# A change to a kernel

A Trainium2 kernel in raw Bass. Each change is traced through the code before it is run; then its result is given, and at the end why.

## The inputs

From the reference program:

~~~python
kernel_name = 'mk_seq_preln_d2_jaxref_r8_2b5cf1'
~~~

The reference program's inputs, by name, type and shape:

~~~text
L0_attn_x: float32 [1, 2048, 128]
L0_attn_wq: float32 [128, 1024]
L0_attn_wk: float32 [128, 1024]
L0_attn_wv: float32 [128, 1024]
L0_attn_wo: float32 [1024, 128]
L0_attn_ws1: float32 [128, 32]
L0_attn_bs1: float32 [32]
L0_attn_ws2: float32 [32, 1]
L0_attn_bs2: float32 [1]
L0_ffn_q_proj_w: float32 [128, 128]
L0_ffn_router_w: float32 [48, 128]
L0_ffn_aux_keys: float32 [512, 128]
L0_ffn_aux_values: float32 [512, 128]
L0_ffn_reliability_mask: float32 [512]
L0_ffn_unc_w1: float32 [32, 128]
L0_ffn_unc_b1: float32 [32]
L0_ffn_unc_w2: float32 [1, 32]
L0_ffn_unc_b2: float32 [1]
L0_ffn_gate_w1: float32 []
L0_ffn_gate_bias: float32 []
L1_attn_Wq: float32 [128, 128]
L1_attn_bq: float32 [128]
L1_attn_Wk: float32 [128, 128]
L1_attn_bk: float32 [128]
L1_attn_Wv: float32 [128, 128]
L1_attn_bv: float32 [128]
L1_attn_Wo: float32 [128, 128]
L1_attn_bo: float32 [128]
L1_ffn_alpha: float32 []
L1_ffn_w_gate: float32 [128, 8]
L1_ffn_b_gate: float32 [8]
L1_ffn_W1m: float32 [128, 512]
L1_ffn_b1m: float32 [512]
L1_ffn_W2m: float32 [512, 128]
L1_ffn_b2m: float32 [128]
L1_ffn_W1e: float32 [8, 128, 512]
L1_ffn_b1e: float32 [8, 512]
L1_ffn_W2e: float32 [8, 512, 128]
L1_ffn_b2e: float32 [8, 128]
~~~

## The kernel

This version passes the check below. Parts that the changes do not touch are left out, as marked.

~~~python
from contextlib import ExitStack
import numpy as np
import concourse.bass as bass
from concourse import mybir
F32 = mybir.dt.float32
BF16 = mybir.dt.bfloat16
F32R = mybir.dt.float32r
U32 = mybir.dt.uint32
ACT = mybir.ActivationFunctionType
ALU = mybir.AluOpType
AX_X = mybir.AxisListType.X
P = 128
N = 2048
D = 128
NT = N // P
BANK = 512
NC = N // BANK
TPB = BANK // P
EPS = 1e-5
# ... lines 20 to 25 left out
H1, HD1 = 16, 8
PARTS = 2
QROWS = PARTS * PARTS * HD1
KROWS = QROWS + PARTS
HALFP = P // 2
VCOLS = 32
# ... lines 32 to 36 left out
def ln_block(nc, m, tag, loads=()):
    with ExitStack() as ctx:
        variance_steps = ctx.enter_context(nc.semaphore(f"{tag}_variance_steps"))
        std_ready = ctx.enter_context(nc.semaphore(f"{tag}_std_ready"))
        rstd_ready = ctx.enter_context(nc.semaphore(f"{tag}_rstd_ready"))
        xn_ready = ctx.enter_context(nc.semaphore(f"{tag}_xn_ready"))
        xn_pool_ready = ctx.enter_context(nc.semaphore(f"{tag}_xn_pool_ready"))
        turned = ctx.enter_context(nc.semaphore(f"{tag}_turned"))
# ... lines 45 to 50 stand in the diff
            for dst, src in loads:
                sp.dma_start(dst, src, allow_slow_non_contiguous=True).then_inc(loaded, 16)
            if loads:
# ... lines 54 to 88 stand in the diff
                for i in range(TPB):
                    t = TPB * c + i
                    mm = nc.tensor.transpose(m.psum[:, c, i * P:(i + 1) * P], m.xn[:, t * D:(t + 1) * D], m.ident[:, :])
                mm.then_inc(turned, 1)
def setup_block(nc, m, a):
    with ExitStack() as ctx:
        zeroed = ctx.enter_context(nc.semaphore("zeroed"))
        patterned = ctx.enter_context(nc.semaphore("patterned"))
        loaded = ctx.enter_context(nc.semaphore("loaded"))
        block = ctx.enter_context(nc.Block())
        @block.sync
        def _(sp):
            sp.dma_start(m.x[:, :].rearrange("p (t d) -> p t d", d=D),
# ... lines 102 to 105 left out
            sp.dma_start(m.bs2[:, :], a["L0_attn_bs2"].rearrange("(o c) -> o c", o=1).broadcast_to([P, 1])).then_inc(loaded, 16)
            sp.wait_ge(loaded, 5 * 16)
        @block.gpsimd
        def _(pool):
            nc.gpsimd.memset(m.ident[:, :], 0.0).then_inc(zeroed, 1)
# ... lines 111 to 113 left out
            nc.gpsimd.memset(m.ones[:, :], 1.0).then_inc(zeroed, 1)
            pool.wait_ge(zeroed, 5)
            nc.gpsimd.affine_select(out=m.ident[:, :], in_=m.ident[:, :], compare_op=ALU.not_equal, fill=1.0,
                                    base=0, pattern=[[-1, P]], channel_multiplier=1).then_inc(patterned, 1)
            nc.gpsimd.affine_select(out=m.identb[:, :], in_=m.identb[:, :], compare_op=ALU.not_equal, fill=1.0,
                                    base=0, pattern=[[-1, P]], channel_multiplier=1).then_inc(patterned, 1)
            for part in range(2):
                for g0 in (0, P // 2):
                    rows = slice(g0, g0 + P // 2)
                    pool.wait_ge(patterned, 2 + 2 * (2 * part + g0 // (P // 2)))
                    i, w = m.split_ident[rows, part, :], m.split_mask[rows, part, :]
                    nc.gpsimd.affine_select(out=i, in_=i, compare_op=ALU.not_equal, fill=1.0,
                                            base=part * P // 2, pattern=[[-1, P]], channel_multiplier=1).then_inc(patterned, 1)
                    nc.gpsimd.affine_select(out=w, in_=w, compare_op=ALU.is_ge, fill=MASKED,
                                            base=part * P // 2, pattern=[[-1, P]], channel_multiplier=1).then_inc(patterned, 1)
def attn0_block(nc, m, a, loads):
    SCALE = HD0 ** -0.5
    TW = 3 * P
    with ExitStack() as ctx:
        def sb(name, shape, dt=F32):
            return ctx.enter_context(nc.sbuf_tensor(name, shape, dt))
        def sem(name):
            return ctx.enter_context(nc.semaphore(name))
        w_cur = sb("w_cur", [P, 2, 3, P])
        wo_cur = sb("wo_cur", [P, 2, D])
        qs = sb("qs", [P, 2, N])
# ... lines 140 to 166 left out
        v_ready, v_saved = sem("v_ready"), sem("v_saved")
# ... lines 168 to 175 left out
        block = ctx.enter_context(nc.Block())
# ... lines 177 to 188 left out
        def _(sp):
# ... lines 190 to 199 left out
            for r in range(0, LAST):
                for b in range(2):
                    sp.wait_ge(v_ready, r * 2 * NC + (b + 1) * NC)
# ... lines 203 to 208 left out
        def _(pe):
            nc.tensor.matmul(m.psum[0:UH, J_B, 0:1], m.ws1[:, :], m.xnT[:, 0:1], start=True, stop=True).then_inc(score_hidden, 1)
# ... lines 211 to 217 left out
            def project(b, c, what, bank):
                if what == "v":
# ... lines 220 to 223 left out
                    mm.then_inc(v_ready, 1)
# ... lines 225 to 230 left out
            def step(r, i, more=True):
                if i < ROUND or more:
# ... lines 233 to 239 left out
                    half = [slice(j * HD0, (j + 1) * HD0) for j in range(2)]
# ... lines 241 to 249 left out
                if job(i, more) and job(i, more)[1:] == (0, "q"):
                    q = job(i, more)[0]
                    pe.wait_ge(w_loaded[q % 2], (r + q // 2) * 48 + 48)
                    pe.wait_ge(v_saved, r * 2 * NC + q * NC)
# ... lines 254 to 264 left out
                if 0 <= w < ROUND or (w >= ROUND and more):
                    b, s = w // NT % 2, w % NT
                    if s == 0:
                        pe.wait_ge(v_saved, r * 2 * NC + (w // NT + 1) * NC)
# ... lines 269 to 278 left out
                if 0 <= w < ROUND:
# ... lines 280 to 283 left out
                    if w % TPB == 0:
                        pe.wait_ge(y_added, r * 2 * NC + w // TPB + 1)
                    nc.tensor.matmul(m.psum[:, Y_B, (w % TPB) * P:(w % TPB + 1) * P],
                                     oT[:, w % 4, :], wo_cur[:, b, :], start=True, stop=True).then_inc(wo_done, 1)
                if job(i, more):
# ... lines 289 to 291 left out
                    elif what == "q":
                        pe.wait_ge(v_saved, r * 2 * NC + q * NC + c)
# ... lines 294 to 300 left out
            for c in range(NC):
# ... lines 302 to 309 left out
                if c >= 1:
                    pe.wait_ge(v_saved, c)
# ... lines 312 to 320 left out
        def _(dve):
            dve.sem_inc(y_added, 1)
            nc.vector.tensor_scalar(ws2r[:, :], m.ones[0:UH, :], m.ws2[:, 0:1], None, ALU.mult).then_inc(ws2_spread, 1)
            nc.vector.tensor_copy(gtok[:, 0:G0], m.xnT[:, 0:G0]).then_inc(token_copied, 1)
            nc.vector.tensor_copy(gtok[:, G0:2 * G0], m.xnT[:, 0:G0]).then_inc(token_copied, 1)
            dve.wait_ge(score_ready, 1)
            nc.vector.tensor_scalar(gate_s[:, :], m.psum[:, Y_B, 0:1], m.bs2[:, 0:1], None, ALU.add).then_inc(score_saved, 1)
# ... lines 328 to 342 left out
            def save_keys(r, q, c, bank):
                dve.wait_ge(k_ready, r * 2 * NC + q * NC + c + 1)
                nc.vector.tensor_copy(kx[:, q % 2, TPB * c:TPB * (c + 1), 0:P],
                                      m.psum[:, bank, :].rearrange("p (t k) -> p t k", t=TPB)).then_inc(k_saved, 1)
            def save_values(r, q, c, bank):
                dve.wait_ge(v_ready, r * 2 * NC + q * NC + c + 1)
# ... lines 349 to 352 left out
                mm.then_inc(v_saved, 1)
            def step(r, i, more=True):
# ... lines 355 to 371 left out
                if 0 <= w < ROUND or (w >= ROUND and more):
                    dve.wait_ge(exp_ready, r * ROUND + w + 1)
                    nc.vector.reciprocal(rtotal[:, w % 4, :], total[:, w % 4, :]).then_inc(rtotal_ready, 1)
# ... lines 375 to 380 left out
                if i % TPB == TPB - 1 and i > LAG:
                    g = i // TPB - 1
                    dve.wait_ge(wo_done, r * ROUND + TPB * (g + 1))
                    dve.wait_ge(y_added, r * 2 * NC + g + 1)
                    xg = m.x[:, g % NC * BANK:(g % NC + 1) * BANK]
                    nc.vector.tensor_tensor(xg, xg, m.psum[:, Y_B, :], ALU.add).then_inc(y_added, 1)
# ... lines 387 to 399 left out
        def _(act):
            act.wait_ge(score_hidden, 1)
            nc.scalar.activation(gate_h[:, :], m.psum[0:UH, J_B, 0:1], ACT.Gelu, bias=m.bs1[:, 0:1]).then_inc(score_gelu, 1)
            def save_queries(r, q, c):
                act.wait_ge(q_ready, r * 2 * NC + q * NC + c + 1)
                nc.scalar.activation(qs[:, q % 2, c * BANK:(c + 1) * BANK], m.psum[:, J_B, :],
                                     ACT.Copy, scale=SCALE).then_inc(q_saved, 1)
            def step(r, i, more=True):
# ... lines 408 to 422 left out
                if 0 <= w < ROUND or (w >= ROUND and more):
                    act.wait_ge(o_ready, r * ROUND + w + 1)
                    nc.scalar.activation(oT[:, w % 4, :], m.psum[:, O_B, 0:P], ACT.Copy).then_inc(o_saved, 1)
# ... lines 426 to 432 left out
            for i in range(LAG, ROUND + LAG):
                step(LAST, i, more=False)
        @block.gpsimd
        def _(pool):
            nc.gpsimd.memset(gv[:, :, :], 0.0).then_inc(zeroed, 1)
            for j in range(2):
                other = slice((1 - j) * HD0, (2 - j) * HD0)
# ... lines 440 to 442 left out
            for p in range(0, PAIRS):
                for w in range(NT):
                    pool.wait_ge(rtotal_ready, p * NT + w + 1)
                    for cols, r in ((slice(0, 2 * P), slice(0, 2)), (slice(2 * P, 2 * WL), slice(2, 4))):
                        prw = pr[:, w % 4, cols].rearrange("p (j c) -> p j c", j=2)
                        rb = rtotal[:, w % 4, r].rearrange("p (j o) -> p j o", o=1).broadcast_to(list(prw.shape))
                        mm = nc.gpsimd.tensor_tensor(prw, prw, rb, ALU.mult)
                    mm.then_inc(probs_ready, 1)
def memory_block(nc, m, a):
    REPLACED = -3e38
    REL_ROW = P // 2
    with ExitStack() as ctx:
        def sb(name, shape, dt=F32):
            return ctx.enter_context(nc.sbuf_tensor(name, shape, dt))
        def sem(name):
            return ctx.enter_context(nc.semaphore(name))
        qyT = sb("qyT", [P, N])
        rqT = sb("rqT", [P, N])
        rkT = sb("rkT", [P, NKEY])
        h1T = sb("h1T", [UH, N])
# ... lines 463 to 477 left out
        edge_rows, sums_filled = sem("edge_rows"), sem("sums_filled")
# ... lines 479 to 488 left out
        block = ctx.enter_context(nc.Block())
        mv = m.moments[:, :].rearrange("p (t c) -> p t c", c=2)
        @block.tensor
        def _(pe):
            for c in range(NC):
                nc.tensor.matmul(m.psum[:, c, :], m.qpT[:, :], m.xnT[:, c * BANK:(c + 1) * BANK],
                                 start=True, stop=True).then_inc(qy_ready, 1)
            for c in range(NC):
                nc.tensor.matmul(m.psum[0:UH, 4 + c, :], m.uw1T[:, :], m.xnT[:, c * BANK:(c + 1) * BANK],
                                 start=True, stop=True).then_inc(h1_ready, 1)
            for c in range(NC):
                pe.wait_ge(qy_saved, c + 1)
                nc.tensor.matmul(m.psum[0:RD, c, :], m.rwT[:, :], qyT[:, c * BANK:(c + 1) * BANK],
# ... lines 502 to 508 left out
            for s in range(NT + 3):
# ... lines 510 to 514 left out
                if s == 1:
# ... lines 516 to 520 left out
                    nc.tensor.matmul(m.psum[:, 6, 0:1], m.ones[:, :], logvar_sum[:, :], start=True, stop=True).then_inc(total_ready, 1)
                t = s - 2
                if 0 <= t < NT:
# ... lines 524 to 526 left out
                    for i in range(NKEY // P):
                        mm = nc.tensor.transpose(m.psum[:, 2 + t % 2, i * P:(i + 1) * P], wt[:, t % 2, i * P:(i + 1) * P],
                                                 m.ident[:, :])
                    mm.then_inc(wT_ready, 1)
                t = s - 3
                if 0 <= t < NT:
# ... lines 533 to 537 left out
                    for i in range(NKEY // P):
                        mm = nc.tensor.matmul(m.psum[:, 6 + t % 2, 0:D], wT[:, t % 2, i * P:(i + 1) * P],
                                              m.av[:, i * D:(i + 1) * D], start=(i == 0), stop=(i == NKEY // P - 1))
                    mm.then_inc(agg_ready, 1)
        @block.sync
        def _(sp):
# ... lines 544 to 546 left out
        def _(pool):
# ... lines 548 to 552 left out
            nc.gpsimd.tensor_tensor(m.x[:, :], m.x[:, :], m.xn[:, :], ALU.add).then_inc(x_added, 1)
            for i, g0 in enumerate((0, HALFP)):
                edge = slice(g0 + QROWS, g0 + HALFP)
                if i:
                    pool.wait_ge(edge_rows, 2)
                else:
                    pool.wait_ge(x_added, 1)
                nc.gpsimd.memset(m.qf[edge, :, :].bitcast(F32), 0.0).then_inc(edge_rows, 1)
                pool.wait_ge(edge_rows, 2 * i + 1)
# ... lines 562 to 567 stand in the diff
                nc.vector.bn_stats(m.stats[:, t * 6:t * 6 + 6], m.xn[:, t * D:(t + 1) * D]).then_inc(stats_ready, 1)
            dve.wait_ge(stats_ready, NT)
            for t in range(NT):
                nc.vector.bn_aggr(m.moments[:, t * 2:t * 2 + 2], m.stats[:, t * 6:t * 6 + 6]).then_inc(var_ready, 1)
            dve.wait_ge(zeroed, 2)
            for c in range(NC + 1):
                dve.wait_ge(rq_ready, c + 1)
                if c < NC:
                    nc.vector.tensor_copy(rqT[0:RD, c * BANK:(c + 1) * BANK], m.psum[0:RD, c, :]).then_inc(rq_saved, 1)
                else:
                    nc.vector.tensor_scalar(rkT[0:RD, :], m.psum[0:RD, c, :], RD ** -0.5, None, ALU.mult).then_inc(rq_saved, 1)
            def gates():
                dve.wait_ge(total_ready, 1)
                nc.vector.tensor_scalar(norm[:, :], m.psum[:, 6, 0:1], 1.0 / N, 1e-6, ALU.mult, ALU.add).then_inc(gate_step, 1)
                dve.wait_ge(gate_step, 1)
                nc.vector.reciprocal(norm[:, :], norm[:, :]).then_inc(gate_step, 1)
                dve.wait_ge(gate_step, 2)
                nc.vector.tensor_scalar(logvar[:, :], logvar[:, :], norm[:, 0:1], 0.5, ALU.mult, ALU.mult).then_inc(gate_step, 1)
                dve.wait_ge(sigmoid_ready, 1)
                dve.wait_ge(gate_step, 3)
                nc.vector.scalar_tensor_tensor(gate[:, :], learned[:, :], 2.5, logvar[:, :], ALU.mult, ALU.add).then_inc(gate_step, 1)
                dve.wait_ge(gate_step, 4)
                nc.vector.tensor_scalar(gate[:, :], gate[:, :], 0.0, 5.0, ALU.max, ALU.min).then_inc(gate_step, 1)
            for s in range(NT + 4):
# ... lines 592 to 595 left out
                if 0 <= t < NT:
                    dve.wait_ge(wt_ready, t + 1)
                    nc.vector.reciprocal(coef[:, t:t + 1], wsum[:, t:t + 1]).then_inc(wsum_ready, 1)
                t = s - 1
                if 0 <= t < NT:
# ... lines 601 to 604 left out
                    nc.vector.scalar_tensor_tensor(wt[:, t % 2, :], sr[:, t % 2, :], REPLACED, ex[:, t % 2, :], ALU.is_equal,
                                                   ALU.mult, accum_out=wsum[:, t:t + 1]).then_inc(wt_ready, 1)
                if s < NT:
                    dve.wait_ge(best_ready, s + 1)
                    nc.vector.tensor_scalar(nbest[:, s:s + 1], best[:, s, 0:1], -1.0, None, ALU.mult).then_inc(nbest_ready, 1)
# ... lines 610 to 613 left out
                if 0 <= t < NT:
# ... lines 615 to 617 left out
                    nc.vector.tensor_scalar(coef[:, t:t + 1], coef[:, t:t + 1], gate[:, t:t + 1], None, ALU.mult).then_inc(coef_ready, 1)
                t = s - 4
                if 0 <= t < NT:
# ... lines 621 to 623 left out
                    xt = m.x[:, t * D:(t + 1) * D]
                    nc.vector.scalar_tensor_tensor(xt, m.psum[:, 6 + t % 2, 0:D], coef[:, t:t + 1], xt,
                                                   ALU.mult, ALU.add).then_inc(y_added, 1)
# ... lines 627 to 629 left out
        def _(act):
            for c in range(NC):
                act.wait_ge(qy_ready, c + 1)
                nc.scalar.activation(qyT[:, c * BANK:(c + 1) * BANK], m.psum[:, c, :], ACT.Copy).then_inc(qy_saved, 1)
            for c in range(NC):
                act.wait_ge(h1_ready, c + 1)
                nc.scalar.activation(h1T[:, c * BANK:(c + 1) * BANK], m.psum[0:UH, 4 + c, :], ACT.Gelu,
                                     bias=m.ub1[:, 0:1]).then_inc(h1_saved, 1)
            act.wait_ge(var_ready, NT)
            nc.scalar.activation(logvar[:, :], mv[:, :, 1], ACT.Ln, bias=m.ones[:, 0:1], accum_out=logvar_sum[:, :])\
                .then_inc(logvar_ready, 1)
            def save_scores(t):
# ... lines 642 to 644 left out
                nc.scalar.activation(sc[:, t % 4, :], m.psum[:, t % 2, :], ACT.Copy).then_inc(sc_saved, 1)
# ... lines 646 to 649 left out
            for s in range(NT + 1):
# ... lines 651 to 657 left out
                    nc.scalar.activation(gate[:, :], gate[:, :], ACT.Sigmoid, scale=m.gw[:, 0:1], bias=m.gb[:, 0:1])\
                        .then_inc(gate_ready, 1)
                t = s - 1
                if 0 <= t < NT:
                    act.wait_ge(wT_ready, t + 1)
                    if t >= 2:
                        act.wait_ge(agg_ready, t - 1)
# ... lines 665 to 670 stand in the diff
            return ctx.enter_context(nc.sbuf_tensor(name, shape, dt))
        def sem(name):
            return ctx.enter_context(nc.semaphore(name))
        wsw = sb("wsw", [P, 2, P])
# ... lines 675 to 686 stand in the diff
        @block.tensor
# ... lines 688 to 694 stand in the diff
                nc.tensor.matmul(m.psum[:, 2 * (u % 3), :], weights[i][:, :], rhs, start=True, stop=True)
                nc.tensor.matmul(m.psum[:, 2 * (u % 3) + 1, :], wsw[:, i, :], rhs, start=True, stop=True).then_inc(qk_ready, 1)
            for c in range(NC):
                if c >= 2:
                    pe.wait_ge(v_saved, c - 1)
                for i in range(TPB):
                    t = c * TPB + i
                    mm = nc.tensor.matmul(m.psum[:, 6 + c % 2, i * P:(i + 1) * P], m.xnT[:, t * P:(t + 1) * P], m.wvT[:, :],
                                          start=True, stop=True)
                mm.then_inc(v_ready, 1)
        @block.vector
        def _(dve):
            for i in range(2):
                src = weights[i][:, :].rearrange("p (f two) -> p f two", two=2)
                dst = wsw[:, i, :].rearrange("p (f two) -> p f two", two=2)
# ... lines 710 to 716 stand in the diff
                cols = slice(c * BANK, (c + 1) * BANK)
                nc.vector.scalar_tensor_tensor(direct[:, u % 2, :], m.psum[:, 2 * (u % 3), :], biases[i][:, 0:1],
                                               m.cos[:, cols], ALU.add, ALU.mult)
                nc.vector.scalar_tensor_tensor(partner[:, u % 2, :], m.psum[:, 2 * (u % 3) + 1, :], biases_sw[i][:, 0:1],
                                               m.sin[:, cols], ALU.add, ALU.mult).then_inc(partner_ready, 1)
                dve.wait_ge(partner_ready, u + 1)
# ... lines 723 to 743 stand in the diff
                                        ALU.subtract).then_inc(low_ready, 1)
# ... lines 745 to 755 stand in the diff
        def sb(name, shape, dt=F32):
            return ctx.enter_context(nc.sbuf_tensor(name, shape, dt))
        def sem(name):
            return ctx.enter_context(nc.semaphore(name))
        SLOTS = 2
        VB = 3
        qf, kf = m.qf, m.kf
        vx = sb("vx", [P, VB, NT, VCOLS])
        pb = sb("pb", [P, 3, NC, BANK])
        rowmax = sb("rowmax", [P, 2, NT, 2])
        nfull = sb("nfull", [P, NT])
        nparts = sb("nparts", [P, PARTS * NT], F32R)
        nT = sb("nT", [PARTS * NT, P], F32R)
        acc = sb("acc", [P, BANK])
        loaded = [sem(f"qk_loaded{b}") for b in range(2 * SLOTS)]
        vx_zeroed, vx_ready = sem("vx_zeroed"), sem("vx_ready")
# ... lines 772 to 776 left out
        block = ctx.enter_context(nc.Block())
        M_B, A_B = 0, 6
        MAXIMA = (0, 1, 2, 3)
        TURNING = (4, 5, 7)
        UNITS = NT * NC
        HALVES = 2 * NT
# ... lines 783 to 796 stand in the diff
            bank = ring[len(bank_of) % len(ring)]
            bank_of[use], freed_by[use] = bank, last_reader.get(bank, (rows_reduced, H1 * HALVES))
            last_reader[bank] = (reader, count)
        take(("max", 0), TURNING, nT_saved, 1)
        for s in range(STEPS):
            for c in range(NC):
                take((s, c), TURNING if s < STEPS - NT else TURNING + MAXIMA, exp_ready, s * NC + c + 1)
                if s % NT == NT - 2 and c == 1 and s // NT + 1 < H1:
                    take(("max", s // NT + 1), TURNING, nT_saved, s // NT + 2)
        @block.sync
        def _(sp):
            def load(h):
                g0, b = group(h), slot(h)
                hd = slice(h * HD1, (h + 1) * HD1)
                for j in range(PARTS):
                    part = slice(g0 + j * PARTS * HD1, g0 + (j + 1) * PARTS * HD1)
                    q = m.q_parts[j, hd, :].rearrange("(o d) n -> o d n", o=1).broadcast_to([PARTS, HD1, N])
                    sp.dma_start(qf[part, b, :].bitcast(F32), q).then_inc(loaded[h % 4], 16)
                    sp.dma_start(kf[part, b, :].bitcast(F32), m.k_parts[:, hd, :]).then_inc(loaded[h % 4], 16)
                if h >= 4:
                    sp.dma_start(qf[g0 + QROWS:g0 + KROWS, b, :].bitcast(F32),
                                 qf[g0 + KROWS:g0 + KROWS + PARTS, b, :].bitcast(F32)).then_inc(loaded[h % 4], 16)
            def max_rows(h):
                g0, b = group(h), slot(h)
                sp.wait_ge(nT_saved, h + 1)
                for j in range(PARTS):
                    sp.dma_start(qf[g0 + QROWS + j:g0 + QROWS + j + 1, b, :].bitcast(F32),
                                 nT[j * NT:(j + 1) * NT, :].bitcast(F32)).then_inc(max_rows_loaded, 16)
            def move_sums(h):
                sp.wait_ge(acc_saved, h + 1)
                for c in range(NC):
                    sp.dma_start(m.attT[h * HD1:(h + 1) * HD1, c * BANK:(c + 1) * BANK],
# ... lines 829 to 835 stand in the diff
            for h in range(H1 - 1):
                max_rows(h + 1)
                if h + 4 < H1:
                    sp.wait_ge(av_done, (h + 1) * NT)
                    load(h + 4)
                move_sums(h)
            move_sums(H1 - 1)
            sp.wait_ge(att_moved, H1 * MOVES)
        @block.tensor
        def _(pe):
# ... lines 846 to 852 stand in the diff
                mm = nc.tensor.matmul(m.psum[:, M_B + (u % 2) * 2 + n % 2, :], qf[g0:g0 + HALFP, b, t * P:(t + 1) * P],
                                      kf[g0:g0 + HALFP, b, c * BANK:(c + 1) * BANK], start=True, stop=True)
                if n % 2:
                    mm.then_inc(rows_ready, 1)
            def free_bank(use):
                if freed_by[use]:
# ... lines 859 to 861 left out
            def turn_max(g):
                bank = free_bank(("max", g))
                pe.wait_ge(nparts_ready, g + 1)
                nc.tensor.transpose(m.psum[0:PARTS * NT, bank, 0:P], nparts[:, :].bitcast(F32), m.ident[:, :]).then_inc(nT_ready, 1)
            def weigh(h, t):
                pe.wait_ge(exp_ready, h * UNITS + (t + 1) * NC)
                if t == 0:
                    if h >= 1:
                        pe.wait_ge(acc_saved, h)
                    pe.wait_ge(vx_ready, h + 1)
                for c in range(NC):
                    mm = nc.tensor.matmul(m.psum[c * VCOLS:(c + 1) * VCOLS, A_B, :], vx[:, h % VB, t, :], pb[:, (h * NT + t) % 3, c, :],
                                          start=(t == 0), stop=(t == NT - 1))
                mm.then_inc(av_done, 1)
            def step(s):
                h, t = s // NT, s % NT
                g0, b = group(h), slot(h)
                if t == 0:
                    pe.wait_ge(max_rows_loaded, (h + 1) * 32)
                def scores(c):
                    bank = free_bank((s, c))
                    nc.tensor.matmul(m.psum[:, bank, :], kf[g0:g0 + HALFP, b, t * P:(t + 1) * P],
                                     qf[g0:g0 + HALFP, b, c * BANK:(c + 1) * BANK], start=True, stop=True).then_inc(st_ready, 1)
                for c in range(NC):
                    n = UNITS + LEAD + s * NC + c
                    if c != 1:
                        scores(c)
                    if n < H1 * UNITS:
                        rows(n // UNITS, n % UNITS)
                    if c == 1:
                        scores(c)
                        if s >= 2:
# ... lines 894 to 907 stand in the diff
            weigh(H1 - 1, NT - 1)
        @block.vector
        def _(dve):
            def reduce_rows(v):
                g, u = v // HALVES, v % HALVES
                dve.wait_ge(rows_ready, v + 1)
# ... lines 914 to 926 left out
        def _(act):
            def save_turned(g):
# ... lines 929 to 931 left out
                nc.scalar.activation(nT[:, :], m.psum[0:PARTS * NT, bank_of[("max", g)], 0:P], ACT.Copy).then_inc(nT_saved, 1)
            def save_sums(h):
# ... lines 934 to 936 left out
                nc.scalar.activation(acc[:, :], m.psum[:, A_B, :], ACT.Copy).then_inc(acc_saved, 1)
# ... lines 938 to 951 left out
        @block.gpsimd
        def _(pool):
            nc.gpsimd.memset(vx[:, :, :, :], 0.0).then_inc(vx_zeroed, 1)
            pool.wait_ge(vx_zeroed, 1)
            nc.gpsimd.memset(vx[:, :, :, HD1:HD1 + 1], 1.0).then_inc(vx_zeroed, 1)
            pool.wait_ge(vx_zeroed, 2)
# ... lines 958 to 964 stand in the diff
                        pool.wait_ge(nT_ready, g)
                    nc.gpsimd.tensor_copy(nparts[:, 0:NT], nfull[:, :]).then_inc(nhigh_ready, 1)
                    pool.wait_ge(nhigh_ready, g + 1)
                    nc.gpsimd.tensor_tensor(nparts[:, NT:PARTS * NT], nfull[:, :], nparts[:, 0:NT].bitcast(F32),
                                            ALU.subtract).then_inc(nparts_ready, 1)
def output1_block(nc, m, a):
    with ExitStack() as ctx:
        def sem(name):
            return ctx.enter_context(nc.semaphore(name))
        attn = ctx.enter_context(nc.sbuf_tensor("attn", [P, N], F32))
        rsums = ctx.enter_context(nc.sbuf_tensor("rsums", [P, BANK], F32))
        biased, rsums_ready, spread, divided = sem("biased"), sem("rsums_ready"), sem("spread"), sem("divided")
        o_ready, x_added = sem("o1_ready"), sem("o1_added")
        block = ctx.enter_context(nc.Block())
        @block.gpsimd
        def _(pool):
            bo = m.bo[:, :].rearrange("p (o d) -> p o d", o=1).broadcast_to([P, NT, D])
            x = m.x[:, :].rearrange("p (t d) -> p t d", d=D)
            nc.gpsimd.tensor_tensor(x, x, bo, ALU.add).then_inc(biased, 1)
        @block.tensor
        def _(pe):
            pe.wait_ge(rsums_ready, 1)
            for c in range(NC):
                rows = slice(c * VCOLS, (c + 1) * VCOLS)
                nc.tensor.matmul(m.psum[:, c, :], m.heads[rows, :], rsums[rows, :], start=True, stop=True).then_inc(spread, 1)
            for c in range(NC):
                pe.wait_ge(divided, c + 1)
                for i in range(TPB):
                    t = c * TPB + i
# ... lines 994 to 997 left out
        def _(dve):
            nc.vector.reciprocal(rsums[:, :], m.sums[:, :]).then_inc(rsums_ready, 1)
            def divide(c):
                cols = slice(c * BANK, (c + 1) * BANK)
                dve.wait_ge(spread, c + 1)
                nc.vector.tensor_tensor(attn[:, cols], m.attT[:, cols], m.psum[:, c, :], ALU.mult).then_inc(divided, 1)
            def add(c):
                dve.wait_ge(o_ready, c + 1)
                xc = m.x[:, c * BANK:(c + 1) * BANK]
                nc.vector.tensor_tensor(xc, xc, m.psum[:, 4 + c, :], ALU.add).then_inc(x_added, 1)
# ... lines 1008 to 1010 left out
            for c in range(NC):
                add(c)
                if c + 2 < NC:
                    divide(c + 2)
def network(m, i, w1, w2, b1, b2):
    return [(m.w1[:, i, :], w1), (m.w2[:, i, :, :], w2.rearrange("(k p) d -> p k d", p=P)),
            (m.b1[:, i, :], b1.rearrange("(k p) -> p k", p=P)), (m.b2[:, i, :], b2.broadcast_to([P, D]))]
def experts_block(nc, m, a):
    K = NETS * HT
    with ExitStack() as ctx:
        def sb(name, shape, dt=F32):
            return ctx.enter_context(nc.sbuf_tensor(name, shape, dt))
        def sem(name):
            return ctx.enter_context(nc.semaphore(name))
        w1, w2, b1, b2 = m.w1, m.w2, m.b1, m.b2
        w2s = sb("w2s", [P, NETS, HT, D])
        b2s = sb("b2s", [P, D])
        hT = sb("hT", [P, K, BANK])
# ... lines 1029 to 1039 left out
        step, logits_ready, exp_done, cf_ready, coef_ready, cfb_saved = (sem("step"), sem("logits_ready"), sem("exp2_ready"),
# ... lines 1041 to 1045 left out
        block = ctx.enter_context(nc.Block())
        START = 2
        @block.sync
        def _(sp):
# ... lines 1050 to 1058 left out
        def _(dve):
            n = [0]
            def chain(ins):
                n[0] += 1
                ins.then_inc(step, 1)
                dve.wait_ge(step, n[0])
            dve.sem_inc(y_added, START)
            chain(nc.vector.tensor_reduce(mean[:, :], m.xnT[:, :], AX_X, ALU.add))
            nc.vector.tensor_scalar(mean[:, :], mean[:, :], 1.0 / N, None, ALU.mult).then_inc(cf_ready, 1)
            dve.wait_ge(logits_ready, 1)
            chain(nc.vector.tensor_tensor(lg[:, :], m.psum[0:1, 6, 0:NE], m.bg[:, :], ALU.add))
# ... lines 1070 to 1072 left out
            chain(nc.vector.reciprocal(psum_1[:, :], psum_1[:, :]))
            chain(nc.vector.tensor_scalar(pw[:, :], pw[:, :], psum_1[:, 0:1], None, ALU.mult))
            chain(nc.vector.max(top[:, :], pw[:, :]))
            nc.vector.max_index(chosen[:, :], top[:, :], pw[:, :]).then_inc(chosen_ready, 1)
            chain(nc.vector.tensor_tensor(nlg[:, :], top[:, 0:1], top[:, 1:2], ALU.add))
            chain(nc.vector.reciprocal(nlg[:, :], nlg[:, :]))
            chain(nc.vector.tensor_scalar(al[:, 1:2], al[:, 0:1], -1.0, 1.0, ALU.mult, ALU.add))
            chain(nc.vector.tensor_copy(cf[:, 0:1], al[:, 0:1]))
            nc.vector.tensor_scalar(cf[:, 1:3], top[:, 0:2], nlg[:, 0:1], al[:, 1:2], ALU.mult, ALU.mult).then_inc(cf_ready, 1)
# ... lines 1082 to 1084 left out
            for i in range(NETS):
                if i >= 1:
                    dve.wait_ge(expert_loaded[i - 1], 64)
                nc.vector.tensor_scalar(w2s[:, i, :, :], w2[:, i, :, :], cfb[:, i:i + 1], None, ALU.mult).then_inc(w2s_ready, 1)
            nc.vector.tensor_scalar(b2s[:, :], b2[:, 0, :], cfb[:, 0:1], None, ALU.mult).then_inc(b2_step, 1)
            for i in range(1, NETS):
                dve.wait_ge(b2_step, i)
                nc.vector.scalar_tensor_tensor(b2s[:, :], b2[:, i, :], cfb[:, i:i + 1], b2s[:, :], ALU.mult, ALU.add).then_inc(b2_step, 1)
            dve.wait_ge(b2_added, 1)
            dve.wait_ge(y_main_ready, 1)
            nc.vector.tensor_tensor(m.x[:, 0:BANK], m.x[:, 0:BANK], m.psum[:, 5, :], ALU.add).then_inc(y_main_added, 1)
            dve.wait_ge(y_main_added, 1)
            for c in range(0, NC):
                dve.wait_ge(y_ready, START + c + 1)
                xc = m.x[:, bass.ds(c * BANK, BANK)]
                nc.vector.tensor_tensor(xc, xc, m.psum[:, 4, :], ALU.add).then_inc(y_added, 1)
        @block.gpsimd
        def _(pool):
            pool.wait_ge(b2_step, NETS)
            x = m.x[:, :].rearrange("p (t d) -> p t d", d=D)
            nc.gpsimd.tensor_tensor(x, x, b2s[:, :].rearrange("p (o d) -> p o d", o=1).broadcast_to([P, NT, D]),
                                    ALU.add).then_inc(b2_added, 1)
        @block.scalar
        def _(act):
            act.sem_inc(h_saved, START)
            act.wait_ge(step, 3)
# ... lines 1111 to 1122 left out
        def _(pe):
            pe.sem_inc(h_ready, START)
            pe.sem_inc(y_ready, START)
            def hidden(c, i):
                for k in range(i * HT, (i + 1) * HT):
                    pe.wait_ge(h_saved, START + c * K + max(k - 3, 0))
                    nc.tensor.matmul(m.psum[:, k % 4, :], w1[:, i, k % HT * P:(k % HT + 1) * P], m.xnT[:, bass.ds(c * BANK, BANK)],
                                     start=True, stop=True).then_inc(h_ready, 1)
            def outputs(c, first, end, bank, ready):
                for j in range(TPB):
# ... lines 1133 to 1142 left out
            nc.tensor.matmul(m.psum[:, 7, 0:NETS], m.ones[0:1, :], cf[:, :], start=True, stop=True).then_inc(coef_ready, 1)
# ... lines 1144 to 1155 left out
def store_block(nc, m, out):
    with ExitStack() as ctx:
        stored = ctx.enter_context(nc.semaphore("stored"))
        block = ctx.enter_context(nc.Block())
        @block.sync
        def _(sp):
            sp.dma_start(out[0].rearrange("(t p) d -> p t d", p=P),
                         m.x[:, :].rearrange("p (t d) -> p t d", d=D)).then_inc(stored, 16)
            sp.wait_ge(stored, 16)
def build(nc, a, out):
    with ExitStack() as ctx:
        def sb(name, shape, dt=F32):
            return ctx.enter_context(nc.sbuf_tensor(name, shape, dt))
        m = Memory()
        m.x = sb("x", [P, NT * D])
        m.xn = sb("xn", [P, NT * D])
        m.xnT = sb("xnT", [P, N])
        m.stats = sb("stats", [P, NT * 6])
        m.moments = sb("moments", [P, NT * 2])
        m.std = sb("std", [P, NT])
        m.rstd = sb("rstd", [P, NT])
        m.ident = sb("ident", [P, P])
        m.identb = sb("identb", [P, P], BF16)
        m.ones = sb("ones", [P, P])
# ... lines 1180 to 1185 left out
        m.psum = ctx.enter_context(nc.psum_tensor("psum", [P, 8, BANK], F32))
# ... lines 1187 to 1193 left out
        m.av = sb("av", [P, NKEY // P * D])
        m.uw1T, m.ub1, m.uw2T, m.ub2 = sb("uw1T", [P, UH]), sb("ub1", [UH, 1]), sb("uw2T", [UH, 1]), sb("ub2", [P, 1])
        m.gw, m.gb = sb("gw", [P, 1]), sb("gb", [P, 1])
        m.woT, m.bo = sb("woT", [P, P]), sb("bo", [P, D])
        m.wqT, m.wkT, m.wvT = sb("wqT", [P, P]), sb("wkT", [P, P]), sb("wvT", [P, P])
        m.bq, m.bk, m.bqs, m.bks, m.bv = sb("bq", [P, 1]), sb("bk", [P, 1]), sb("bqs", [P, 1]), sb("bks", [P, 1]), sb("bv", [P, D])
        m.cos, m.sin = sb("cos", [P, N]), sb("sin", [P, N])
        m.heads = sb("heads", [P, P])
        freq = (1.0 / np.float32(10000.0) ** (np.arange(0, HD1, 2, dtype=np.float32) / HD1)).astype(np.float32)
        angle = np.arange(N, dtype=np.float32)[None, :] * np.repeat(freq, 2)[:, None]
        sign = np.where(np.arange(HD1) % 2, 1.0, -1.0).astype(np.float32)[:, None]
        cos_t = nc.inline_tensor(np.tile(np.cos(angle), (H1, 1)).astype(np.float32), "cos_table").ap()
        sin_t = nc.inline_tensor(np.tile(np.sin(angle) * sign, (H1, 1)).astype(np.float32), "sin_table").ap()
        loads = [(m.qpT[:, :], a["L0_ffn_q_proj_w"]), (m.rwT[:, :], a["L0_ffn_router_w"]), (m.akT[:, :], a["L0_ffn_aux_keys"]),
                 (m.av[:, :].rearrange("p (k d) -> p k d", d=D), a["L0_ffn_aux_values"].rearrange("(k p) d -> p k d", p=P)),
                 (m.uw1T[:, :], a["L0_ffn_unc_w1"]), (m.ub1[:, :], column(a["L0_ffn_unc_b1"])), (m.uw2T[:, :], a["L0_ffn_unc_w2"]),
                 (m.ub2[:, :], row(a["L0_ffn_unc_b2"]).broadcast_to([P, 1])), (m.gw[:, :], row(a["L0_ffn_gate_w1"]).broadcast_to([P, 1])),
                 (m.gb[:, :], row(a["L0_ffn_gate_bias"]).broadcast_to([P, 1])),
                 (m.wqT[:, :], a["L1_attn_Wq"]), (m.wkT[:, :], a["L1_attn_Wk"]), (m.wvT[:, :], a["L1_attn_Wv"]),
                 (m.woT[:, :], a["L1_attn_Wo"]), (m.bq[:, :], column(a["L1_attn_bq"])), (m.bk[:, :], column(a["L1_attn_bk"])),
                 (m.bv[:, :], row(a["L1_attn_bv"]).broadcast_to([P, D])), (m.bo[:, :], row(a["L1_attn_bo"]).broadcast_to([P, D]))]
# ... lines 1215 to 1217 left out
        rows = np.arange(P)[:, None] % VCOLS
        head_t = nc.inline_tensor((rows == np.arange(P)[None, :] // HD1).astype(np.float32), "head_table").ap()
        loads += [(m.cos[:, :], cos_t), (m.sin[:, :], sin_t), (m.heads[:, :], head_t)]
        attn0_block(nc, m, a, loads)
        ln_block(nc, m, "ln1")
        with ExitStack() as layer:
# ... lines 1224 to 1229 stand in the diff
            m.k_parts = nc.dram_tensor("k_parts", [PARTS, P, N], F32, kind="Internal").ap()
            ln_block(nc, m, "ln2")
            project1_block(nc, m, a)
            attn1_block(nc, m, a)
            output1_block(nc, m, a)
        with ExitStack() as layer:
            def lb(name, shape, dt=F32):
                return layer.enter_context(nc.sbuf_tensor(name, shape, dt))
            m.wg, m.bg, m.alpha = lb("wg", [P, NE]), lb("bg", [1, NE]), lb("alpha", [1, 1])
            m.w1 = lb("w1", [P, NETS, HID])
            m.w2 = lb("w2", [P, NETS, HT, D])
            m.b1, m.b2 = lb("b1", [P, NETS, HT]), lb("b2", [P, NETS, D])
# ... lines 1242 to 1253 left out
def kernel(**inputs):
# ... lines 1255 to 1269 left out
    out = nc.dram_tensor("out_0", (1, N, D), F32, kind="ExternalOutput").ap()
# ... lines 1271 to 1273 left out
~~~

## The check

Each version is built for the chip and then run in the instruction-level simulator with its race detector on. The run must end, and the outputs must be finite and agree with the reference within bounds. A version can fail by a data race, a semaphore race, a deadlock, NaN or inf, wrong values, a read of memory that it has not written, or a refusal by the build. The simulator fills memory that was never written with NaN and refuses most reads of bytes that still belong to an earlier tile. The race detector takes semaphore waits and drains, with what follows from them, as order. Queue order serves between TensorE's matmuls and transposes, except in the row-tile case below; on another engine it does not order a compute instruction's write after an earlier compute instruction's read, whatever the distance. It also counts as data races, when nothing orders them, two engines on one PSUM bank and 32-partition quadrant, reads included; two matmuls from different row tiles of one tiling mode into one bank and quadrant; and two Pool instructions in which different Q7 cores both read or both write the same 16 partitions, the cores being counted from each operand's start partition. A wait on an engine's compute instruction covers its earlier compute instructions. Most reads of SBUF or PSUM bytes last written under another tensor's name are refused, padding included.

## Change 1, to the kernel above

~~~diff
--- before.py
+++ after.py
@@ -45,6 +45,8 @@
         loaded = ctx.enter_context(nc.semaphore(f"{tag}_loaded")) if loads else None
         block = ctx.enter_context(nc.Block())
         POOL_TILE = TPB - 1
+        HALF = NT // 2
+        FILLERS = 6
         mv = m.moments[:, :].rearrange("p (t c) -> p t c", c=2)
         @block.sync
         def _(sp):
@@ -54,35 +56,58 @@
                 sp.wait_ge(loaded, 16 * len(loads))
         @block.vector
         def _(dve):
-            for t in range(NT):
-                nc.vector.bn_stats(m.stats[:, t * 6:t * 6 + 6], m.x[:, t * D:(t + 1) * D]).then_inc(variance_steps, 1)
-            dve.wait_ge(variance_steps, NT)
-            for t in range(NT):
-                nc.vector.bn_aggr(m.moments[:, t * 2:t * 2 + 2], m.stats[:, t * 6:t * 6 + 6]).then_inc(variance_steps, 1)
-            dve.wait_ge(variance_steps, 2 * NT)
-            nc.vector.tensor_scalar(m.rstd[:, :], mv[:, :, 1], EPS, None, ALU.add).then_inc(variance_steps, 1)
-            dve.wait_ge(std_ready, 1)
-            nc.vector.reciprocal(m.rstd[:, :], m.std[:, :]).then_inc(rstd_ready, 1)
-            dve.wait_ge(rstd_ready, 1)
-            for t in range(NT):
-                if t % TPB != POOL_TILE:
-                    nc.vector.tensor_scalar(m.xn[:, t * D:(t + 1) * D], m.x[:, t * D:(t + 1) * D],
-                                            mv[:, t, 0:1], m.rstd[:, t:t + 1], ALU.subtract, ALU.mult).then_inc(xn_ready, 1)
+            def stats(half):
+                for t in range(half * HALF, (half + 1) * HALF):
+                    nc.vector.bn_stats(m.stats[:, t * 6:t * 6 + 6], m.x[:, t * D:(t + 1) * D]).then_inc(variance_steps, 1)
+            def variances(half, steps):
+                own = slice(half * HALF, (half + 1) * HALF)
+                dve.wait_ge(variance_steps, steps)
+                for t in range(half * HALF, (half + 1) * HALF):
+                    nc.vector.bn_aggr(m.moments[:, t * 2:t * 2 + 2], m.stats[:, t * 6:t * 6 + 6]).then_inc(variance_steps, 1)
+                dve.wait_ge(variance_steps, steps + HALF)
+                nc.vector.tensor_scalar(m.rstd[:, own], mv[:, own, 1], EPS, None, ALU.add).then_inc(variance_steps, 1)
+            def invert(half):
+                own = slice(half * HALF, (half + 1) * HALF)
+                dve.wait_ge(std_ready, half + 1)
+                nc.vector.reciprocal(m.rstd[:, own], m.std[:, own]).then_inc(rstd_ready, 1)
+            def normalise(half):
+                dve.wait_ge(rstd_ready, half + 1)
+                for t in range(half * HALF, (half + 1) * HALF):
+                    if t % TPB != POOL_TILE:
+                        nc.vector.tensor_scalar(m.xn[:, t * D:(t + 1) * D], m.x[:, t * D:(t + 1) * D],
+                                                mv[:, t, 0:1], m.rstd[:, t:t + 1], ALU.subtract, ALU.mult).then_inc(xn_ready, 1)
+            stats(0)
+            variances(0, HALF)
+            stats(1)
+            invert(0)
+            variances(1, 3 * HALF + 1)
+            normalise(0)
+            invert(1)
+            normalise(1)
         @block.gpsimd
         def _(pool):
-            pool.wait_ge(rstd_ready, 1)
             for t in range(POOL_TILE, NT, TPB):
+                pool.wait_ge(rstd_ready, t // HALF + 1)
                 nc.gpsimd.tensor_scalar(m.xn[:, t * D:(t + 1) * D], m.x[:, t * D:(t + 1) * D],
                                         mv[:, t, 0:1], m.rstd[:, t:t + 1], ALU.subtract, ALU.mult).then_inc(xn_pool_ready, 1)
         @block.scalar
         def _(act):
-            act.wait_ge(variance_steps, 2 * NT + 1)
-            nc.scalar.activation(m.std[:, :], m.rstd[:, :], ACT.Sqrt).then_inc(std_ready, 1)
+            for half in range(2):
+                own = slice(half * HALF, (half + 1) * HALF)
+                act.wait_ge(variance_steps, (2 * HALF + 1, 4 * HALF + 2)[half])
+                nc.scalar.activation(m.std[:, own], m.rstd[:, own], ACT.Sqrt).then_inc(std_ready, 1)
             for c in range(NC):
                 act.wait_ge(turned, c + 1)
                 nc.scalar.activation(m.xnT[:, c * BANK:(c + 1) * BANK], m.psum[:, c, :], ACT.Copy)
         @block.tensor
         def _(pe):
+            def keep_clock():
+                nc.tensor.matmul(m.psum[:, NC, 0:P], m.ident[:, :], m.ones[:, :], start=True, stop=True)
+            for step in range(2, 3 * HALF, 2):
+                pe.wait_ge(variance_steps, step)
+                keep_clock()
+            for _ in range(FILLERS):
+                keep_clock()
             for c in range(NC):
                 pe.wait_ge(xn_ready, (TPB - 1) * (c + 1))
                 pe.wait_ge(xn_pool_ready, c + 1)
@@ -562,6 +587,8 @@
                 nc.gpsimd.memset(m.kf[edge, :, :].bitcast(F32), 1.0).then_inc(edge_rows, 1)
             pool.wait_ge(edge_rows, 4)
             nc.gpsimd.memset(m.sums[:, :], 1.0).then_inc(sums_filled, 1)
+            pool.wait_ge(sums_filled, 1)
+            nc.gpsimd.memset(m.fill[:, :].bitcast(F32), 1.0).then_inc(sums_filled, 1)
         @block.vector
         def _(dve):
             for t in range(NT):
@@ -665,6 +692,17 @@
                     nc.scalar.activation(wT[:, t % 2, :], m.psum[:, 2 + t % 2, :], ACT.Copy).then_inc(wT_saved, 1)
                 if s + 2 < NT:
                     save_scores(s + 2)
+def load_first(m, sp, u):
+    i, c = 1 - u // NC, u % NC
+    cols = slice(c * BANK, (c + 1) * BANK)
+    sp.wait_ge(m.stored[u % 2], 16 * (u // 2 + 1))
+    for j in range(PARTS):
+        part = slice(j * PARTS * HD1, (j + 1) * PARTS * HD1)
+        if i:
+            sp.dma_start(m.kf[part, 0, cols].bitcast(F32), m.k_parts[:, 0:HD1, cols]).then_inc(m.first_k, 16)
+        else:
+            q = m.q_parts[j, 0:HD1, cols].rearrange("(o d) n -> o d n", o=1).broadcast_to([PARTS, HD1, BANK])
+            sp.dma_start(m.qf[part, 0, cols].bitcast(F32), q).then_inc(m.first_q[c], 16)
 def project1_block(nc, m, a):
     with ExitStack() as ctx:
         def sb(name, shape, dt=F32):
@@ -675,12 +713,11 @@
         direct = sb("direct", [P, 2, BANK])
         partner = sb("partner", [P, 2, BANK])
         rot = sb("rot", [P, 3, BANK])
-        parts = sb("parts", [P, 2, PARTS, N], F32R)
+        parts = m.parts
         swapped = sem("swapped")
         qk_ready, partner_ready = sem("qk_ready"), sem("partner_ready")
         rot_ready, high_ready, low_ready = sem("rot_ready"), sem("high_ready"), sem("part_low_ready")
         v_ready, v_saved = sem("v1_ready"), sem("v1_saved")
-        stored = sem("parts_stored")
         block = ctx.enter_context(nc.Block())
         weights, biases, biases_sw = (m.wqT, m.wkT), (m.bq, m.bk), (m.bqs, m.bks)
         JOBS = 2 * NC
@@ -688,7 +725,7 @@
         def _(pe):
             pe.wait_ge(swapped, 4)
             for u in range(JOBS):
-                i, c = u // NC, u % NC
+                i, c = 1 - u // NC, u % NC
                 if u >= 3:
                     pe.wait_ge(partner_ready, u - 2)
                 rhs = m.xnT[:, c * BANK:(c + 1) * BANK]
@@ -710,7 +747,7 @@
                 for k in range(2):
                     nc.vector.tensor_copy(dst[:, :, k], src[:, :, 1 - k]).then_inc(swapped, 1)
             for u in range(JOBS):
-                i, c = u // NC, u % NC
+                i, c = 1 - u // NC, u % NC
                 dve.wait_ge(qk_ready, u + 1)
                 if u >= 2:
                     dve.wait_ge(rot_ready, u - 1)
@@ -723,21 +760,20 @@
                 if u >= 3:
                     dve.wait_ge(low_ready, u - 2)
                 nc.vector.tensor_tensor(rot[:, u % 3, :], direct[:, u % 2, :], partner[:, u % 2, :], ALU.add).then_inc(rot_ready, 1)
-            bv = m.bv[:, :].rearrange("p (o d) -> p o d", o=1).broadcast_to([P, TPB, D])
-            for c in range(NC):
-                dve.wait_ge(v_ready, c + 1)
-                nc.vector.tensor_tensor(m.v1[:, c * TPB:(c + 1) * TPB, :],
-                                        m.psum[:, 6 + c % 2, :].rearrange("p (t d) -> p t d", d=D), bv, ALU.add).then_inc(v_saved, 1)
         @block.scalar
         def _(act):
             for u in range(JOBS):
-                i, c = u // NC, u % NC
+                i, c = 1 - u // NC, u % NC
                 act.wait_ge(rot_ready, u + 1)
                 nc.scalar.activation(parts[:, i, 0, c * BANK:(c + 1) * BANK], rot[:, u % 3, :], ACT.Copy).then_inc(high_ready, 1)
+            for c in range(NC):
+                act.wait_ge(v_ready, c + 1)
+                nc.scalar.activation(m.v1[:, c * TPB:(c + 1) * TPB, :].rearrange("p t d -> p (t d)"), m.psum[:, 6 + c % 2, :],
+                                     ACT.Copy).then_inc(v_saved, 1)
         @block.gpsimd
         def _(pool):
             for u in range(JOBS):
-                i, c = u // NC, u % NC
+                i, c = 1 - u // NC, u % NC
                 pool.wait_ge(high_ready, u + 1)
                 cols = slice(c * BANK, (c + 1) * BANK)
                 nc.gpsimd.tensor_tensor(parts[:, i, 1, cols], rot[:, u % 3, :], parts[:, i, 0, cols].bitcast(F32),
@@ -745,11 +781,13 @@
         @block.sync
         def _(sp):
             for u in range(JOBS):
-                i, c = u // NC, u % NC
+                i, c = 1 - u // NC, u % NC
                 cols = slice(c * BANK, (c + 1) * BANK)
                 sp.wait_ge(low_ready, u + 1)
-                sp.dma_start((m.q_parts, m.k_parts)[i].rearrange("s r n -> r s n")[:, :, cols], parts[:, i, :, cols].bitcast(F32)).then_inc(stored, 16)
-            sp.wait_ge(stored, 16 * JOBS)
+                sp.dma_start((m.q_parts, m.k_parts)[i].rearrange("s r n -> r s n")[:, :, cols],
+                             parts[:, i, :, cols].bitcast(F32)).then_inc(m.stored[u % 2], 16)
+                if u >= 1:
+                    load_first(m, sp, u - 1)
 def attn1_block(nc, m, a):
     SCALE = HD1 ** -0.5
     with ExitStack() as ctx:
@@ -783,14 +821,14 @@
         LEAD = 12
         STEPS = H1 * NT
         LOAD = 16 * 2 * PARTS
-        KICK = 4
+        UNITS_OF_CHUNK = TPB * NC
         MOVES = 16 * 2 * NC
         def group(h):
             return h % 2 * HALFP
         def slot(h):
             return h // 2 % SLOTS
         def load_count(h):
-            return LOAD + (h // 4) * (LOAD + 16)
+            return (LOAD if h % 4 else 0) + (h // 4) * (LOAD + 16)
         bank_of, freed_by = {}, {}
         last_reader = {bank: None for bank in TURNING}
         def take(use, ring, reader, count):
@@ -829,7 +867,9 @@
                                  acc[c * VCOLS:c * VCOLS + HD1, :]).then_inc(att_moved, 16)
                     sp.dma_start(m.sums[c * VCOLS + h:c * VCOLS + h + 1, :],
                                  acc[c * VCOLS + HD1:c * VCOLS + HD1 + 1, :]).then_inc(att_moved, 16)
-            for h in range(3):
+            sp.wait_ge(m.stored[0], 16 * NC)
+            load_first(m, sp, 2 * NC - 1)
+            for h in range(1, 3):
                 load(h)
             max_rows(0)
             load(3)
@@ -846,7 +886,11 @@
             def rows(g, n):
                 t, c, u = n // NC, n % NC, n // 2
                 g0, b = group(g), slot(g)
-                if n == 0:
+                if n == 0 and g == 0:
+                    pe.wait_ge(m.first_k, 16 * PARTS * NC)
+                if g == 0 and n % UNITS_OF_CHUNK == 0:
+                    pe.wait_ge(m.first_q[n // UNITS_OF_CHUNK], 16 * PARTS)
+                if n == 0 and g:
                     pe.wait_ge(loaded[g % 4], load_count(g))
                 if n % 2 == 0 and g * HALVES + u >= 2:
                     pe.wait_ge(rows_reduced, g * HALVES + u - 1)
@@ -894,14 +938,18 @@
                             weigh((s - 2) // NT, (s - 2) % NT)
                         if t == NT - 2 and h + 1 < H1:
                             turn_max(h + 1)
+            def keep_clock(g0):
+                rows_of = slice(g0, g0 + HALFP)
+                nc.tensor.matmul(m.psum[:, A_B if g0 else TURNING[1], :], m.fill[rows_of, 0:P], m.fill[rows_of, :],
+                                 start=True, stop=True)
             for n in range(UNITS):
                 rows(0, n)
+                keep_clock(HALFP)
             for n in range(LEAD):
-                if n == 4:
+                if n == 8:
                     turn_max(0)
                 rows(1, n)
-            for _ in range(KICK):
-                nc.tensor.matmul(m.psum[:, A_B, :], m.ident[:, :], m.xnT[:, 0:BANK], start=True, stop=True)
+                keep_clock(0)
             for s in range(STEPS):
                 step(s)
             weigh(H1 - 1, NT - 2)
@@ -958,7 +1006,8 @@
             for h in range(H1):
                 if h >= VB:
                     pool.wait_ge(av_done, (h - VB + 1) * NT)
-                nc.gpsimd.tensor_copy(vx[:, h % VB, :, 0:HD1], m.v1[:, :, h * HD1:(h + 1) * HD1]).then_inc(vx_ready, 1)
+                bv = m.bv[:, h * HD1:(h + 1) * HD1].rearrange("p (o d) -> p o d", o=1).broadcast_to([P, NT, HD1])
+                nc.gpsimd.tensor_tensor(vx[:, h % VB, :, 0:HD1], m.v1[:, :, h * HD1:(h + 1) * HD1], bv, ALU.add).then_inc(vx_ready, 1)
                 for g in (range(VB) if h == VB - 1 else (h,) if h >= VB else ()):
                     pool.wait_ge(nmax_ready, g + 1)
                     if g >= 1:
@@ -1224,6 +1273,11 @@
             def lb(name, shape, dt=F32):
                 return layer.enter_context(nc.sbuf_tensor(name, shape, dt))
             m.qf, m.kf = lb("qf", [P, 2, N], F32R), lb("kf", [P, 2, N], F32R)
+            m.fill = lb("fill", [P, BANK], F32R)
+            m.parts = lb("parts", [P, 2, PARTS, N], F32R)
+            m.stored = [layer.enter_context(nc.semaphore(f"parts_stored{i}")) for i in range(2)]
+            m.first_k = layer.enter_context(nc.semaphore("first_k"))
+            m.first_q = [layer.enter_context(nc.semaphore(f"first_q{c}")) for c in range(NC)]
             m.v1, m.attT, m.sums = lb("v1", [P, NT, D]), lb("attT", [P, N]), lb("sums", [P, BANK])
             memory_block(nc, m, a)
             m.q_parts = nc.dram_tensor("q_parts", [PARTS, P, N], F32, kind="Internal").ap()
~~~

### Trace

1. Inventory, in the diff's order.
 - ln_block: HALF=8 and FILLERS=6; statistics, sqrt, reciprocal and normalise go by halves; waits on `variance_steps`, `std_ready`, `rstd_ready`; `keep_clock` matmuls into PSUM bank 4.
 - memory_block: Pool memset of new `m.fill`, second `sums_filled` increment.
 - new `load_first`: loads of head 0 into `m.kf`/`m.qf`, slot 0; `m.stored`, `m.first_k`, `m.first_q`.
 - project1_block: `parts` moves to the layer; k goes before q; v saved by ACT without bias; two store semaphores, no final wait.
 - attn1_block: `load_count`, `load(0)` replaced, waits in `rows`, `keep_clock` into banks 6 and 5, `turn_max(0)` at n == 8, KICK removed, bias added in `vx`.
 - build: `fill`, `parts` and seven semaphores allocated.

2. LN counts. `stats(0)` brings `variance_steps` to 8; `variances(0, 8)` waits 8, eight bn_aggr reach 16, it waits 16, the add gives 17. `stats(1)` gives 25. `variances(1, 25)` waits 25, reaches 33, waits 33 and ends at 34. ACT waits (17, 34), which match. All increments come from DVE, so no wait can be met by a different engine.

3. Can the half operations overlap wrongly? ACT reads `rstd[0:8]` while DVE goes on with `stats` rows 8..15. DVE overwrites `rstd[0:8]` in `invert(0)` only after `std_ready` 1, which is the ACT read's completion. `variances(1)` writes `moments` and `rstd` columns of half 1, while Pool reads those of half 0. `invert(1)` waits `std_ready` 2. `normalise(half)` waits `rstd_ready` half+1. Pool tiles 3, 7 wait 1 and tiles 11, 15 wait 2. `rstd_ready` covers the earlier bn_aggr too. Three DVE tiles per chunk give `xn_ready` 3, 6, 9, 12, as PE waits. No cycle: `invert(0)` needs ACT, which needs only 17, already issued.

4. LN `keep_clock`. PE waits 2, 4, ..., 22, all below 34. The operands `m.ident` and `m.ones` are fp32 and filled in setup_block. Output is `m.psum[:, 4, 0:P]`; transposes use banks 0..3 and ACT reads only `m.psum[:, c, :]`, c<4. No other engine touches bank 4 in this block, and it is overwritten by start=True matmuls later. Full-array matmuls follow each other on one queue, so the rewrites are ordered.

5. `m.fill`. Pool writes all [P, BANK] through a bitcast to F32 after `sums_filled` 1. Partition starts are 0, so the cores match. A wait on `sums_filled` for 1 elsewhere would still be met. The full tile is written under its own name before attn1 reads it. Lines 544-546 are left out; nothing printed there needs the old final value.

6. Space. `parts` is 2*2*2048*4 = 32768 bytes and `fill` 2048, now live in memory_block as well. Layer: qf, kf 32768; fill 2048; parts 32768; v1 8192; attT 8192; sums 2048; together 86016. Outside the layer: x, xn, xnT 24576, cos and sin 16384, and about 12000 of weights, identities and masks as far as shapes show, near 53000. memory_block: qyT, rqT, h1T 24576, rkT 2048, sc (four slots) 8192, sr, ex, wt, wT 16384, small ones about 1000, near 52200. The total is about 191000 against about 212,800 (the Trainium skill, SBUF: about 208 KiB usable). Some declarations are left out, but the margin is some 21000 bytes.

7. project1 order. u=0..3 gives i=1 (k), u=4..7 gives i=0 (q), the same formula on PE, DVE, ACT, Pool and SP. Slots `u % 2`, `u % 3` and all u-based waits keep their meaning, since only i changed. Both `wsw` halves are ready by `swapped` 4.

8. v path. PE writes bank 6 + c%2 and for c>=2 waits `v_saved` c-1, so bank 6 is rewritten after ACT's first copy. ACT waits `v_ready` c+1, on the last matmul of the chunk. Banks 0..5 serve q/k, so DVE never shares bank 6 or 7 with ACT. The destination flattens [P, 4, 128] to 512 contiguous elements, equal to the source. The bias is restored in attn1: `vx` = v1 columns + `m.bv` columns broadcast over NT, both SBUF, legal for Pool. `m.bv` is in the loads of attn0. Values agree.

9. Stores. Unit u increments `m.stored[u % 2]`. At iteration u=1, `load_first(0)` waits stored[0] >= 16, with only store 0 issued on it. At u=4, `load_first(3)` waits stored[1] >= 32: stores 1, 3 are all that were issued there. At u=7, `load_first(6)` waits stored[0] >= 64: stores 0, 2, 4, 6. In attn1, stored[0] >= 64 and then stored[1] >= 64 in `load_first(7)` cover every store before `load(1)` reads the DRAM arrays. Every wait equals the full sum issued, which meets the skill's warning (DMA) about several DMAs sharing a semaphore.

10. DMAs left in flight at the end of project1: is anything freed under them? Store 7 reads `parts`, now layer-owned and not written again; loads write `m.qf`/`m.kf`, also layer-owned, and the semaphores are too. The block's local `rot` is not a DMA operand. That closes it.

11. Loads of head 0. k: kf rows 0..15 and 16..31, four chunks, two DMAs each: `first_k` total 128; PE waits 16*2*4 = 128. q: chunk c gets two DMAs, 32 on `first_q[c]`; PE waits 32 at n = 0, 16, 32, 48. `rows(0, n)` reads q columns t*128, t = n//4: n=15 is t=3 in chunk 0, n=16 is t=4 in chunk 1. All four are awaited before step(0). Rows 32..63 come from the memory_block edge memsets. Source [2, 8, 512] and destination [16, 512] have equal element counts.

12. `load_count`: h=0 is no longer asked (`if n == 0 and g`). h=4: 0+80; load(4) adds 4*16+16 = 80 on loaded[0]. h=5: 64+80 = 144 on loaded[1]. h=8: 160. load(4) overwrites slot 0 after `av_done`, behind all matmuls that awaited first_k and first_q. No WAW remains open.

13. `keep_clock(HALFP)`: fill rows 64..127, row tile 64, bank 6, between `rows(0, n)` of row tile 0 in banks 0..3. Different row tiles, different banks. Bank 6 is next written by `weigh`, K=128. Does queue order suffice there? `weigh` waits `exp_ready`, whose chain starts at a later score matmul (`st_ready`), so completion covers keep_clock. Closed by that wait.

14. `keep_clock(0)`: row tile 0, bank 5, beside `rows(1, n)` of row tile 64 in banks 0..3. ("max", 0) takes TURNING[0] = 4, so the ACT read of the turned maxima is in bank 4, not 5. Use (0, 0) takes index 1, bank 5 with no freeing wait. Its matmul uses group(0) = rows 0..63, the same row tile as keep_clock(0); queue order serves. Group 1 first writes scores at s=16, far behind waits. No fault.

15. `turn_max(0)` at n == 8: PE now needs `rows_reduced` 33 at n=4 and 34 at n=6 before the turn. Those reductions need only `rows_ready` in the printed line `dve.wait_ge(rows_ready, v + 1)`; v=32 and 33 are ready from PE's n=0..3. The DVE loop is in left-out lines, and nothing printed makes it wait on `nT_saved`. Pool reaches g=0 at h=2 with no `av_done` wait, and `max_rows(0)` on SP stands behind load(1), which PE needs. No cycle shown.

16. Forecast: no fault was found. The riskiest new access is the unawaited bank-5 reuse between `keep_clock(0)` and score (0, 0); it closes because `group(0)` makes both row tile 0. The DMAs crossing the block end close on the `m.stored[1]` wait in `load_first(m, sp, 2 * NC - 1)` and the first_k/first_q waits. Remaining doubt is in the left-out DVE loop and buffer declarations.

Verdict before the run: it passes the check (chance of passing: 86 in 100).

### Result

The version passed the check. It also gave the right result on a Trainium2 chip.

## Why change 1 passed

A near version failed with a data race:

~~~text
PsumBankConflict: PSUM bank conflict (core 0): PE WRITE(psum) and the earlier PE WRITE(psum) both use PSUM bank 6, partitions 0-31, and nothing orders them: the earlier instruction is PE instruction #2307 and engine PE is only synchronized with PE instructions through #2302. PSUM collision: two Tensor Engine matmuls from different row tiles (stationary operands at SBUF partitions 64 and 0, tiling mode 64x128) write the same PSUM bank quadrant (partitions 0-127 and 0-127) without ordering. The PE array runs different row tiles of one tiling mode concurrently; on trn2 this is NRT error 1004 (PSUM_COLLISION) at 4 or more fp32 columns per matmul and silently wrong sums at 1-2 columns.
[cut]
~~~

From that version to this one:

~~~diff
--- before.py
+++ after.py
@@ -941,5 +941,5 @@
             def keep_clock(g0):
                 rows_of = slice(g0, g0 + HALFP)
-                nc.tensor.matmul(m.psum[:, A_B, :], m.fill[rows_of, 0:P], m.fill[rows_of, :],
+                nc.tensor.matmul(m.psum[:, A_B if g0 else TURNING[1], :], m.fill[rows_of, 0:P], m.fill[rows_of, :],
                                  start=True, stop=True)
             for n in range(UNITS):
~~~

The easiest place to break is the pair of filler loops in attn1_block. `keep_clock(HALFP)` takes its operands from SBUF partition 64 and `keep_clock(0)` from partition 0: two row tiles of one tiling mode. The check's rule, repeated in the message and in the Trainium skill on PSUM, is that queue order does not order such matmuls in one bank and quadrant.

`A_B if g0 else TURNING[1]` puts the first kind in bank 6 and the second in bank 5. The near version wrote `m.psum[:, A_B, :]` for both, and the run reported two PE writes to bank 6 from partitions 64 and 0. The pair is likely the last `keep_clock(HALFP)` and the first `keep_clock(0)`. Between them stands only `rows(1, 0)`, which waits for its loads on `loaded[1]`, a DMA count, and for `rows_reduced` at 31. The second wait covers PE through `rows(0, 61)`; the last filler of row tile 64 is five matmuls later, which agrees with #2302 and #2307.

The new bank is safe too. `turn_max(0)` takes bank 4. Score (0, 0) takes bank 5 without a freeing wait, but it reads rows 0 to 63, the fillers' own row tile, so queue order serves. In bank 6 the next writer is `weigh`, which first waits on `exp_ready`, reached only through later score matmuls.

The trace in hindsight. The forecast was right. Steps 13 and 14 decided it: they place the row-tile-64 fillers in bank 6 and the row-tile-0 fillers in bank 5, and trace the next writer of each. The trace never states outright that one shared bank would have raced, and step 16 ranks the bank-5 reuse by score (0, 0) above that split, though the near run shows the split is what matters. The counts recompute: `variance_steps` 17 and 34, `first_k` 128, `first_q` 32, `load_count` 80, 144 and 160. Steps 6 and 15 rested partly on left-out declarations and the left-out DVE loop; the pass settles both doubts for the check, and the separate chip run gave the right result.

To carry over. When filler matmuls are added from both 64-row halves of the array in one tiling mode, check that the two row tiles never write one PSUM bank and quadrant without a wait that covers the earlier one or an explicit drain between them, since TensorE queue order does not count across row tiles of one tiling mode.
